# A change to a kernel

A Trainium2 kernel in raw Bass. Each change is traced through the code before it is run; then its result is given, and at the end why.

## The inputs

From the reference program:

~~~python
kernel_name = 'mk_adaln_d1_jaxref_r8_2d4b5d'
~~~

The reference program's inputs, by name, type and shape:

~~~text
L0_attn_hidden_states: float32 [4, 1024, 256]
L0_attn_w_qkv: float32 [768, 256]
L0_attn_b_qkv: float32 [768]
L0_attn_w_out: float32 [256, 256]
L0_attn_b_out: float32 [256]
L0_ffn_down_w: float32 [256, 128]
L0_ffn_down_b: float32 [128]
L0_ffn_up_w: float32 [128, 256]
L0_ffn_up_b: float32 [256]
L0_ffn_router_w: float32 [256, 8]
L0_ffn_router_b: float32 [8]
L0_ffn_shared_w1: float32 [128, 128]
L0_ffn_shared_b1: float32 [128]
L0_ffn_shared_w2: float32 [128, 128]
L0_ffn_shared_b2: float32 [128]
L0_ffn_core_w: float32 [256, 256]
L0_ffn_core_b: float32 [256]
L0_ffn_e0_w1: float32 [128, 128]
L0_ffn_e0_b1: float32 [128]
L0_ffn_e0_w2: float32 [128, 128]
L0_ffn_e0_b2: float32 [128]
L0_ffn_e1_w1: float32 [128, 256]
L0_ffn_e1_b1: float32 [256]
L0_ffn_e1_w2: float32 [256, 128]
L0_ffn_e1_b2: float32 [128]
L0_ffn_e2_w1: float32 [128, 384]
L0_ffn_e2_b1: float32 [384]
L0_ffn_e2_w2: float32 [384, 128]
L0_ffn_e2_b2: float32 [128]
L0_ffn_e3_w1: float32 [128, 512]
L0_ffn_e3_b1: float32 [512]
L0_ffn_e3_w2: float32 [512, 128]
L0_ffn_e3_b2: float32 [128]
L0_ffn_e4_w1: float32 [128, 128]
L0_ffn_e4_b1: float32 [128]
L0_ffn_e4_w2: float32 [128, 128]
L0_ffn_e4_b2: float32 [128]
L0_ffn_e5_w1: float32 [128, 256]
L0_ffn_e5_b1: float32 [256]
L0_ffn_e5_w2: float32 [256, 128]
L0_ffn_e5_b2: float32 [128]
L0_ffn_e6_w1: float32 [128, 384]
L0_ffn_e6_b1: float32 [384]
L0_ffn_e6_w2: float32 [384, 128]
L0_ffn_e6_b2: float32 [128]
L0_ffn_e7_w1: float32 [128, 512]
L0_ffn_e7_b1: float32 [512]
L0_ffn_e7_w2: float32 [512, 128]
L0_ffn_e7_b2: float32 [128]
L0_c: float32 [4, 256]
L0_wmod: float32 [256, 1536]
~~~

## The kernel

This version passes the check below. Parts that the changes do not touch are left out, as marked.

~~~python
import concourse.bass as bass
from concourse import mybir
from contextlib import ExitStack
B, S, D, L = 4, 1024, 256, 128
P = 128
DC = D // P
TB = S // P
CH = 512
HB = S // CH
NCH = B * HB
TC = CH // P
HID = [128, 256, 384, 512, 128, 256, 384, 512]
# ... lines 13 to 32 left out
NA, NPIN, NW, LAG = 4, 6, 3, 2
LATE = 4
EARLY = NCH - LATE
# ... lines 36 to 44 left out
class Chain:
    def __init__(self, eng, sem, base=0):
        self.eng, self.sem, self.base, self.n = eng, sem, base, 0
    def mark(self, ins):
        self.n += 1
        ins.then_inc(self.sem, 1)
        return self.base + self.n
    def link(self, ins):
        self.eng.wait_ge(self.sem, self.mark(ins))
# ... lines 54 to 59 left out
    def __init__(self, src, shape, turn=False, scale=1.0, hi=None, lo=None, expert=None, batch=None, dst=None):
        self.src, self.shape, self.turn, self.scale = src, shape, turn, scale
        self.hi, self.lo, self.expert, self.batch, self.dst = hi, lo, expert, batch, dst
class Norm:
    def __init__(self, keep, name):
        self.stat, self.mv = keep("stat" + name, [P, TB, 6]), keep("mv" + name, [P, TB, 2])
        self.ve, self.rstd, self.nmr = (keep(n + name, [P, TB]) for n in ("ve", "rstd", "nmr"))
def adaln_block(nc, a, out):
    ctx = ExitStack()
    with ctx:
        def keep(name, shape, dt=fp32):
            return ctx.enter_context(nc.sbuf_tensor(name, shape, dt))
        def sems(*names):
            return [ctx.enter_context(nc.semaphore(n)) for n in names]
        hf_dram = nc.dram_tensor("hf_dram", (NCH, P, DC, CH), fp32, kind="Internal").ap()
        rows_dram = nc.dram_tensor("rows_dram", (B, 4, D), fp32, kind="Internal").ap()
# ... lines 76 to 80 left out
        x_all = keep("x_all", [P, B * TB, D])
# ... lines 82 to 87 left out
        ident = keep("ident", [P, P])
# ... lines 89 to 112 left out
        bqk = keep("bqk", [P, DC])
# ... lines 114 to 119 left out
        normP, normF = Norm(keep, "P"), Norm(keep, "F")
# ... lines 121 to 129 left out
        with lists:
            pay = lists.enter_context(nc.sbuf_tensor("pay", [P, B * TB, 2, ROW], fp32))
# ... lines 132 to 134 left out
        with attn:
            def sba(name, shape, dt=fp32, stack=attn):
                return stack.enter_context(nc.sbuf_tensor(name, shape, dt))
# ... lines 138 to 141 left out
            Ah = sba("Ah", [P, DC, D], fp32r)
            Al = sba("Al", [P, DC, D], fp32r)
            Mh = sba("Mh", [P, DC, D], fp32r)
            Ml = sba("Ml", [P, DC, D], fp32r)
# ... lines 146 to 155 left out
            setup = ExitStack()
            with setup:
                wmod = sba("wmod", [P, DC, 6 * D], fp32, setup)
                wqkv = sba("wqkv", [P, 3 * DC, D], fp32, setup)
                wout = sba("wout", [P, DC, D], fp32, setup)
                woT = sba("woT", [P, DC, D], fp32, setup)
                crow = sba("crow", [B, D], fp32, setup)
                sig = sba("sig", [B, D], fp32, setup)
                scr = sba("sc_rows", [B, D], fp32, setup)
# ... lines 165 to 178 stand in the diff
            prob = sba("prob", [P, 2, S])
            pTh = sba("pTh", [P, TB, P], fp32r)
            pTl = sba("pTl", [P, TB, P], fp32r)
            fh = sba("fh", [P, DC, S], fp32r)
            fl = sba("fl", [P, DC, S], fp32r)
# ... lines 184 to 218 left out
        with first_psum:
            bank = [first_psum.enter_context(nc.psum_tensor(f"bank{k}", [P, 512], fp32)) for k in range(8)]
# ... lines 221 to 257 left out
        def row(t):
            return x_all[:, t, :]
        def chunk_rows(c):
            return slice(c * TC, (c + 1) * TC)
        def late_turn(c):
            return NT0 + c - EARLY
        def late_unit(c):
# ... lines 265 to 275 stand in the diff
         lg_ready, lt_ready, lt_read, cur_ready, rows_ps, rows_made, c_ps, c_taken, hf_stored, d_ready, e_ready, mm_ready,
         cnt_ps, pos_ready, gates_ready, pay_ready, scattered) = sems(
            "ga_in", "gv_in", "w_taken", "w_split", "z_made", "w_zeroed", "xvar_ready", "xshift_ready", "xhat_ready",
            "fvar_ready", "fshift_ready", "xhatF_ready", "turned", "fturned", "keys_ready", "hff_ready", "ht_ready", "f_ready",
            "q_ps", "qh_ready", "ql_ready", "v_ps", "vh_ready", "vl_ready", "sc_ready", "negm_ready", "p_ready", "pt_ready",
            "pth_ready", "ptl_ready", "pv_ready", "xp_ready", "x1_ready", "lg_ps", "lg_ready", "lt_ready", "lt_read",
            "cur_ready", "rows_ps", "rows_made", "c_ps", "c_taken", "hf_stored", "d_ready", "e_ready", "mm_ready", "cnt_ps",
            "pos_ready", "gates_ready", "pay_ready", "scattered")
        (row2_in, ug_in, gxh_ready, gxf_ready, core_ps, xop_ready, tin_ps, g_ready, gl_ready, pre_ps, pre_ready, al_ready,
         a_used, ysh_ready, os_ready, tout_ps, om_ready, tab_ready, xr_ready, ys_ready, yt_ps, t1_ready, yh_ready, yl_ready,
         up_ps, od_ready, dve_s, pool_s) = sems(
# ... lines 287 to 289 left out
        x_in = sems(*[f"x_in{b}" for b in range(B)])
        filled = sems(*[f"filled{q}" for q in range(B)])
        w_in, w_stored = sems("w_in0", "w_in1"), sems("w_stored0", "w_stored1")
        h_in, cg_in, gxl_ready = sems("h_in0", "h_in1"), sems("cg_in0", "cg_in1"), sems("gxl_even", "gxl_odd")
        pin_in = sems(*[f"pin_in{k}" for k in range(NPIN)])
        tl_in = sems(*[f"tl_in{k}" for k in range(NPIN)])
        w1_in = sems(*[f"w1_in{k}" for k in range(NW)])
        w2_in = sems(*[f"w2_in{k}" for k in range(NW)])
        y_sent, sent = sems("y_sent0", "y_sent1"), sems("sent0", "sent1")
        y_in = sems(*[f"y_in{k}" for k in range(NCH)])
# ... lines 300 to 302 left out
        for e in range(E):
            n = HID[e] // P
            if e == 6:
                pieces.append(Piece(span_of(a["shared_w1"]), (1, P), hi=sw1[:, 0:1, :], lo=sw1[:, 1:2, :]))
                pieces.append(Piece(span_of(a["shared_w2"]), (1, L), scale=0.1, hi=sw2[:, 0:1, :], lo=sw2[:, 1:2, :]))
            pieces.append(Piece(a[f"e{e}_w1"].rearrange("l (q n) -> l q n", n=n), (P, n), turn=True, dst=wexp[e, :, 0, :, 0:n * P]))
            pieces.append(Piece(a[f"e{e}_w2"].rearrange("(p n) l -> p n l", n=n), (n, L), expert=e, dst=wexp[e, :, 1, :, 0:n * L]))
        for b in range(B):
            pieces.append(Piece(a["core_w"].rearrange("(c p) n -> p c n", p=P), (DC, D), batch=b, dst=cg_dram[b]))
            pieces.append(Piece(span_of(a["up_w"]), (1, D), batch=b, dst=ug_dram[b]))
        out_of = [k for k, piece in enumerate(pieces) if piece.dst is not None]
# ... lines 314 to 316 left out
        EXPERT_PIECES = 1 + max(k for k, piece in enumerate(pieces) if piece.expert is not None)
# ... lines 318 to 323 left out
        def y_at(c, k):
            b, half = c // HB, c % HB
            lo = k * B * S + b * S
            return y_dram[lo:lo + S].rearrange("(p t) w -> p t w", t=TB)[:, half * TC:(half + 1) * TC, :]
        def out_at(c):
            return out[c // HB].rearrange("(p h t) d -> h p t d", h=HB, t=TC)[c % HB]
# ... lines 330 to 338 stand in the diff
                def column(dst, name, n):
                    sp.dma_start(dst, a[name].rearrange("(p n) -> p n", n=n)).then_inc(b_in, 16)
                column(b1c[:, 0:1], "shared_b1", 1)
                column(b2c[:, 0:1], "shared_b2", 1)
                column(downbc[:], "down_b", 1)
                for e in range(E):
                    n, u = HID[e] // P, FIRST_UNIT[e + 1]
                    column(b1c[:, u:u + n], f"e{e}_b1", n)
                    column(b2c[:, e + 1:e + 2], f"e{e}_b2", 1)
                load_x(1)
                def load(k):
                    if k >= 2:
                        sp.wait_ge(w_taken, k - 1)
                    sp.dma_start(staged(k), pieces[k].src).then_inc(w_in[k % 2], 16)
                    if pieces[k].batch is not None:
                        sp.dma_start(grow[:, k % 2, :], rows_dram[pieces[k].batch, 1, :].partition_broadcast(P)).then_inc(w_in[k % 2], 16)
                def store(k):
                    if pieces[k].dst is not None:
                        n = out_of.index(k)
                        wide = pieces[k].dst.shape[-1]
                        sp.wait_ge(w_split, n + 1)
                        sp.dma_start(pieces[k].dst, wst[:, n % 2, :, 0:wide].bitcast(fp32)).then_inc(w_stored[n % 2], 16)
                def fill(n):
                    q, e = n // E, n % E
                    lo = e * REGION + q * S
                    sp.dma_start(region[lo:lo + S].rearrange("(k p j) w -> p k (j w)", p=P, j=JT),
                                 zrow[:].rearrange("p j w -> p (j w)").unsqueeze(1).to_broadcast([P, S // TT, JT * ROW])
                                 ).then_inc(filled[q], 16)
                def clear(n):
                    e = CLEARED[n // 4]
                    used = HID[e] // P
                    sp.dma_start(wexp[e, :, n // 2 % 2, n % 2, used * P:].rearrange("p (j q) -> p j q", q=P),
# ... lines 371 to 378 stand in the diff
                sp.dma_start(ga_bc[:], rows_dram[:, 0, :].partition_broadcast(P)).then_inc(ga_in, 16)
                load_x(3)
                sp.wait_ge(z_made, 1)
                spare = (SPAN - DUMMY) // TT
                sp.dma_start(region[DUMMY:SPAN].rearrange("(k p j) w -> p k (j w)", p=P, j=JT),
                             zrow[:].rearrange("p j w -> p (j w)").unsqueeze(1).to_broadcast([P, spare, JT * ROW])).then_inc(filled[0], 16)
# ... lines 385 to 409 left out
                for sem in w_stored:
                    sp.wait_ge(sem, 16 * (E + B))
# ... lines 412 to 415 left out
                sp.dma_start(row2[:], rows_dram[:, 2, :].partition_broadcast(P)).then_inc(row2_in, 16)
# ... lines 417 to 477 left out
            def _(pool):
                g = nc.gpsimd
                pc = Chain(pool, pool_s)
                def root_and_shift(n, lo, hi, seen, count, made):
                    pool.wait_ge(seen, count)
                    g.tensor_scalar(n.nmr[:, lo:hi], n.mv[:, lo:hi, 0], -1.0, 0.0, ALU.mult, ALU.add)
                    pc.link(g.tensor_tensor(n.rstd[:, lo:hi], n.ve[:, lo:hi], halfneg[:, lo:hi], ALU.pow))
                    g.tensor_tensor(n.nmr[:, lo:hi], n.nmr[:, lo:hi], n.rstd[:, lo:hi], ALU.mult).then_inc(made, 1)
                pc.link(g.memset(ident[:], 0.0))
                g.affine_select(out=ident[:], in_=ident[:], compare_op=ALU.not_equal, fill=1.0,
# ... lines 488 to 493 stand in the diff
                    g.memset(j512[:, e:e + 1], float(e * TT))
                    g.memset(eoff[:, e:e + 1], float(e * REGION))
                    g.memset(base[:, e:e + 1], float(e * REGION))
                g.memset(ones2[:], 1.0)
# ... lines 498 to 504 stand in the diff
                                        base=0, pattern=[[1, E], [-1, E]], channel_multiplier=0))
                pc.link(g.memset(wtri[:], 1.0))
                pc.link(g.affine_select(out=wtri[:], in_=wtri[:], compare_op=ALU.is_gt, fill=0.0,
                                        base=0, pattern=[[1, P]], channel_multiplier=-1))
# ... lines 509 to 519 left out
                g.tensor_scalar(rwp[:, :, 0:E], rwraw[:], 1.0, 0.0, ALU.mult, ALU.add)
                pc.link(g.tensor_scalar(rwh[:, :, 0:E], rwraw[:], 1.0, 0.0, ALU.mult, ALU.add))
                g.tensor_tensor(rwp[:, :, E:2 * E], rwraw[:], rwh[:, :, 0:E].bitcast(fp32), ALU.subtract)
                for e, h in enumerate(HID):
                    g.tensor_scalar(rb_bc[:, e:e + 1], rbraw[:, e:e + 1], 1.0, -COST_LAMBDA * (2 * L * h), ALU.mult, ALU.add)
# ... lines 525 to 533 left out
                g.tensor_copy(sb1[:], b1c[:, 0:1]).then_inc(bias_split, 1)
                def split_piece(k):
                    piece = pieces[k]
                    landed = sum(16 * (1 + (p.batch is not None)) for n, p in enumerate(pieces[:k + 1]) if n % 2 == k % 2)
                    pool.wait_ge(w_in[k % 2], landed)
# ... lines 539 to 547 left out
                    hi, lo = piece.hi, piece.lo
                    if piece.dst is not None:
# ... lines 550 to 552 left out
                        hi, lo = (wst[:, n % 2, w, 0:wide].rearrange("p (x y) -> p x y", x=s0) for w in range(2))
# ... lines 554 to 560 left out
                    if piece.expert is not None:
                        for j in range(s0):
                            u = FIRST_UNIT[piece.expert + 1] + j
                            pc.link(g.tensor_scalar(wtmp[:], raw[:, j, :], a0c[:, u:u + 1], 0.0, ALU.mult, ALU.add))
                            pc.link(g.tensor_tensor(u0[:, piece.expert, :], u0[:, piece.expert, :], wtmp[:], ALU.add))
                    pool.sem_inc(w_taken, 1)
                def scatter(r, lo, hi):
# ... lines 568 to 572 left out
                    for n in range(lo, hi):
# ... lines 574 to 579 left out
                for b in range(B):
                    for t in range(TB):
                        pool.wait_ge(xhat_ready, b * TB + t + 1)
                        g.tensor_tensor(row(b * TB + t), row(b * TB + t), gv_bc[:, b, :], ALU.add).then_inc(xp_ready, 1)
                    if b == 0:
                        pool.wait_ge(a0_made, 1)
                    for k in share(b, 0):
                        split_piece(k)
# ... lines 588 to 594 stand in the diff
                        split_piece(k)
                    root_and_shift(normF, 0, TC, fvar_ready, 2 * b + 1, fshift_ready)
                    if b:
                        scatter(b - 1, TB + TC, 2 * TB)
                    for k in share(b, 2):
                        split_piece(k)
                    root_and_shift(normF, TC, TB, fvar_ready, 2 * b + 2, fshift_ready)
# ... lines 602 to 604 left out
                def add_rows(n):
# ... lines 606 to 608 left out
                    pair = x_all[:, 2 * n:2 * n + 2, :]
                    g.tensor_tensor(pair, pair, row2[:, b:b + 1, :].to_broadcast([P, 2, D]), ALU.add).then_inc(xr_ready, 1)
# ... lines 611 to 629 left out
                for s in range(NCH):
                    pool.wait_ge(y_in[s], 32)
                    g.tensor_tensor(ybuf[:, s, 0], ybuf[:, s, 0], ybuf[:, s, 1], ALU.add).then_inc(ys_ready, 1)
            @block.scalar
            def _(act):
                sa = nc.scalar.activation
                act.dma_start(crow[:], a["c"]).then_inc(c_in, 16)
                act.dma_start(wout[:], a["w_out"].rearrange("(c p) o -> p c o", p=P)).then_inc(wo_in, 16)
                def column(dst, src):
                    act.dma_start(dst, src.rearrange("(c p o) -> p c o", p=P, o=1),
# ... lines 640 to 654 stand in the diff
                    act.wait_ge(fshift_ready, 2 * f + half + 1)
                    for t in range(half * TC, (half + 1) * TC):
                        normalise(normF, t, row(f * TB + t), xhatF_ready)
                def modulate_keys(p, half):
                    if half == 0:
                        act.wait_ge(cur_ready, 2 * p + 1)
                    for c in range(DC):
                        n = 2 * half + c
                        act.wait_ge(turned, p * 4 + n + 1)
                        sa(quad[n], quad[n], ACT.Identity, scale=cur[:, 0, 1, c:c + 1],
                           bias=cur[:, 0, 0, c:c + 1]).then_inc(keys_ready, 1)
                def modulate_ffn(f, half, bank_of):
                    i = f * HB + half
                    if half == 0:
                        act.wait_ge(cur_ready, 2 * f + 2)
# ... lines 670 to 672 left out
                    for c in range(DC):
                        act.wait_ge(fturned, f * 4 + 2 * half + c + 1)
                        last = sa(hff[:, c, :], bank_of(c), ACT.Identity, scale=cur[:, 1, 1, c:c + 1], bias=cur[:, 1, 0, c:c + 1])
# ... lines 676 to 681 left out
                def queries_high(p, n):
                    half, c = n // 2, n % 2
                    act.wait_ge(q_ps, p * 4 + n + 1)
                    sa(qh[:, c, half * CH:(half + 1) * CH], quad[n], ACT.Identity, bias=bqk[:, c:c + 1]).then_inc(qh_ready, 1)
                def values_high(p, n):
                    act.wait_ge(v_ps, p * 4 + n + 1)
                    sa(vh[:, 2 * n:2 * n + 2, :].rearrange("p t d -> p (t d)"), vbank[n], ACT.Copy).then_inc(vh_ready, 1)
                def logits(f, half, src):
# ... lines 690 to 692 left out
                    sa(lg[:], src[0:2 * E, :], ACT.Copy).then_inc(lg_ready, 1)
                def double_rows(f, half):
                    act.wait_ge(rows_made, f * TB + (half + 1) * TC)
                    tiles = slice(f * TB + half * TC, f * TB + (half + 1) * TC)
                    sa(pay[:, tiles, 1, 0:L], pay[:, tiles, 0, 0:L], ACT.Copy).then_inc(pay_ready, 1)
                def route_tanh(r, part):
                    _, lo, hi = ROUTES[r]
                    act.wait_ge(d_ready, 2 * r + part + 1)
                    dst = d8[:, lo:hi, :] if part == 0 else dp[:, lo:hi]
                    sa(dst, dst, ACT.Tanh, scale=0.5).then_inc(e_ready, 1)
# ... lines 703 to 708 left out
                def tiles(b):
                    routed, more = b > 0, b + 1 < B
                    softmax(b, 0)
                    for t in range(TB):
                        for n, (high, low, src) in enumerate(turned_halves):
                            act.wait_ge(pt_ready, 2 * (b * TB + t) + n + 1)
                            sa(high, src, ACT.Copy).then_inc(pth_ready, 1)
# ... lines 716 to 723 left out
                        if more and t in (5, 6):
                            normalise_next(b + 1, (t - 5) * TC, (t - 4) * TC)
# ... lines 726 to 730 left out
                def boundary(f):
# ... lines 732 to 735 left out
                    values_high(p, 0)
                    values_high(p, 1)
                    normalise_ffn(f, 1)
                    values_high(p, 2)
                    logits(f, 0, quad[0])
# ... lines 741 to 753 stand in the diff
                sa(a0c[:], b1c[:], ACT.Gelu).then_inc(a0_made, 1)
                for b in range(B):
                    tiles(b)
                    if b + 1 < B:
                        boundary(b)
                def gelu_both(n):
# ... lines 760 to 762 left out
                    sa(gh[:, n % 2, :], tin_bank(n), ACT.Gelu, bias=downbc[:])
                    sa(tin_bank(n), tin_bank(n), ACT.Gelu, bias=downbc[:]).then_inc(g_ready, 1)
                def gelu_x(c):
# ... lines 766 to 768 left out
                    sa(gxh[:, c % 2], hin[:, c % 2], ACT.Gelu).then_inc(gxh_ready, 1)
                    sa(hin[:, c % 2], hin[:, c % 2], ACT.Gelu).then_inc(gxf_ready, 1)
                def hidden(m, bias):
# ... lines 772 to 774 left out
                    sa(ah[:, m % NA, :], pre_bank(m), ACT.Gelu, bias=bias)
                    sa(pre_bank(m), pre_bank(m), ACT.Gelu, bias=bias).then_inc(pre_ready, 1)
                def shared_out(c):
                    act.wait_ge(a_used, (c if c < EARLY else late_unit(c)) + 1)
                    sa(ysh[:, c, :], acc_a[:], ACT.Identity, bias=call[:]).then_inc(ysh_ready, 1)
                modulate_ffn(B - 1, 0, lambda c: quad[2 + c])
                gelu_x(0)
                act.wait_ge(bias_split, 1)
# ... lines 783 to 795 left out
                for sem in w_stored:
                    act.wait_ge(sem, 16 * (E + B))
# ... lines 798 to 814 left out
                def gelu_in(n):
                    act.wait_ge(tin_ps, n + 1)
                    sa(tin_bank(n), tin_bank(n), ACT.Gelu, bias=downbc[:]).then_inc(g_ready, 1)
# ... lines 818 to 834 left out
                for s in range(NCH):
# ... lines 836 to 840 left out
                    sa(gh[:, s % 2, :], sum_bank(s), ACT.Copy).then_inc(yh_ready, 1)
            @block.vector
            def _(dve):
# ... lines 844 to 848 left out
                v.tensor_tensor(scr[:], crow[:], sig[:], ALU.mult).then_inc(sc_made, 1)
                dve.wait_ge(sc_turned, 1)
                v.tensor_copy(scT[:].rearrange("p k b -> p (k b)"), bank[6][:, 0:DC * B]).then_inc(scT_made, 1)
                def aggregate(n, lo, hi, sem):
                    for t in range(lo, hi):
                        last = v.bn_aggr(n.mv[:, t, :], n.stat[:, t, :])
                    dc.link(last)
                    v.tensor_scalar(n.ve[:, lo:hi], n.mv[:, lo:hi, 1], LN_EPS, None, ALU.add).then_inc(sem, 1)
                def split_keys(p, half):
                    for c in range(DC):
                        n = 2 * half + c
                        cols = slice(half * CH, (half + 1) * CH)
                        dve.wait_ge(keys_ready, p * 4 + n + 1)
                        dc.link(v.tensor_copy(hTh[:, c, cols], quad[n]))
                        v.tensor_tensor(hTl[:, c, cols], quad[n], hTh[:, c, cols].bitcast(fp32),
                                        ALU.subtract).then_inc(ht_ready, 1)
                def queries_low(p, n):
                    half, c = n // 2, n % 2
                    cols = slice(half * CH, (half + 1) * CH)
                    dve.wait_ge(qh_ready, p * 4 + n + 1)
                    v.scalar_tensor_tensor(ql[:, c, cols], quad[n], bqk[:, c:c + 1], qh[:, c, cols].bitcast(fp32),
                                           ALU.add, ALU.subtract).then_inc(ql_ready, 1)
                def values_low(p, n):
                    dve.wait_ge(vh_ready, p * 4 + n + 1)
                    pair = slice(2 * n, 2 * n + 2)
                    v.tensor_tensor(vl[:, pair, :].rearrange("p t d -> p (t d)"), vbank[n],
                                    vh[:, pair, :].rearrange("p t d -> p (t d)").bitcast(fp32), ALU.subtract).then_inc(vl_ready, 1)
                def row_max(b, t):
                    dve.wait_ge(sc_ready, b * TB + t + 1)
                    dc.link(v.reduce_max(mx[:, t:t + 1], sc[:, t % 2, :], AX))
# ... lines 879 to 934 stand in the diff
                def residual(b, t):
                    dve.wait_ge(pv_ready, b * TB + t + 1)
                    dc.link(v.reciprocal(rinv[:, t:t + 1], rsum[:, t:t + 1]))
                    dc.link(v.scalar_tensor_tensor(ot[:], ob[t % 2][:, 0:D], rinv[:, t:t + 1], ga_bc[:, b, :], ALU.mult, ALU.mult))
                    v.tensor_tensor(row(b * TB + t), ot[:], row(b * TB + t), ALU.add).then_inc(x1_ready, 1)
                def stats1(b, t):
                    dve.wait_ge(x1_ready, b * TB + t + 1)
                    return v.bn_stats(normF.stat[:, t, :], row(b * TB + t))
                def split_ffn(f, half):
                    cols = slice(half * CH, (half + 1) * CH)
# ... lines 945 to 949 left out
                def take_rows(f, j, src):
                    dve.wait_ge(rows_ps, f * TB + j + 2)
                    v.reduce_sum(pay[:, f * TB + j:f * TB + j + 2, 0, 0:L], src.rearrange("p (t w l) -> p t l w", t=2, w=2),
                                 AX).then_inc(rows_made, 2)
                def take_logits(r):
                    b, lo, hi = ROUTES[r]
                    dve.wait_ge(lt_ready, HB * b + hi // TC)
                    v.tensor_copy(lt[:, lo:hi, :].rearrange("p t e -> p (t e)"), ob[0][:, lo * 2 * E:hi * 2 * E]).then_inc(lt_read, 1)
                def route(r, part):
                    b, lo, hi = ROUTES[r]
# ... lines 960 to 962 left out
                    if part == 0:
# ... lines 964 to 969 left out
                        v.tensor_tensor(d8[:, some], m8[:, some], m8[:, some, 0:1].to_broadcast(every), ALU.subtract).then_inc(d_ready, 1)
# ... lines 971 to 978 left out
                        v.tensor_tensor(mm_rows[:, 0:n, :], k01[:, some, 0, :], k01[:, some, 1, :], ALU.add).then_inc(mm_ready, 1)
                    elif part == 1:
# ... lines 981 to 987 left out
                        v.tensor_tensor(dp[:, some], dp[:, some], ssum[:, some], ALU.mult).then_inc(d_ready, 1)
                    else:
                        dve.wait_ge(e_ready, r * 2 + 2)
                        v.tensor_scalar(pay[:, tiles, 0, GATE], dp[:, some], -0.5, 0.5, ALU.mult, ALU.add)
                        v.tensor_scalar(pay[:, tiles, 1, GATE], dp[:, some], 0.5, 0.5, ALU.mult, ALU.add).then_inc(gates_ready, 1)
                def place_rows(r):
                    b, lo, hi = ROUTES[r]
# ... lines 995 to 1003 left out
                def tiles(b):
                    routed, more = b > 0, b + 1 < B
                    for t in range(TB):
                        for n, (high, low, src) in enumerate(turned_halves):
                            dve.wait_ge(pth_ready, 2 * (b * TB + t) + n + 1)
                            v.tensor_tensor(low, src, high.bitcast(fp32), ALU.subtract).then_inc(ptl_ready, 1)
# ... lines 1010 to 1031 left out
                        if more and t < 4:
                            if t == 0:
                                dve.wait_ge(x_in[b + 1], 16)
# ... lines 1035 to 1039 left out
                        if t == 4:
                            v.tensor_copy(cur[:, 1], modc[:, b, 2:4, :]).then_inc(cur_ready, 1)
                            if more:
                                v.tensor_copy(cur[:, 0], modc[:, b + 1, 0:2, :]).then_inc(cur_ready, 1)
# ... lines 1044 to 1087 left out
                def core_out(c, n):
                    dve.wait_ge(core_ps, 2 * c + n + 1)
                    pair = x_all[:, c * TC + 2 * n:c * TC + 2 * n + 2, :].rearrange("p t d -> p (t d)")
                    v.tensor_tensor(pair, pre[:, 1 + n, :], pair, ALU.add).then_inc(xop_ready, 1)
# ... lines 1092 to 1150 left out
                def tile_sum(i):
# ... lines 1152 to 1154 left out
                    v.tensor_scalar(os[:, i % 2, :], acc_bank(EARLY + i), tl[:, i % NPIN, QU:QU + 1], None, ALU.add).then_inc(os_ready, 1)
                def tile_out(i):
# ... lines 1157 to 1159 left out
                    v.tensor_tensor(ysb[:, i % 2], tout[:], pin[:, i % NPIN, :, GATE:GATE + 1].to_broadcast([P, JT, P]),
                                    ALU.mult).then_inc(om_ready, 1)
# ... lines 1162 to 1179 left out
                def sum_in(s):
                    dve.wait_ge(yt_ps, s + 1)
                    dve.wait_ge(ysh_ready, NCH)
                    v.tensor_tensor(sum_bank(s), sum_bank(s), ysh[:, ORDER[s], :], ALU.add).then_inc(t1_ready, 1)
# ... lines 1184 to 1186 left out
                def last_out(s):
# ... lines 1188 to 1192 left out
                    v.tensor_tensor(od[:, s % 2].rearrange("p t d -> p (t d)"), up_banks(s),
                                    x_all[:, chunk_rows(ORDER[s]), :].rearrange("p t d -> p (t d)"), ALU.add).then_inc(od_ready, 1)
# ... lines 1195 to 1203 left out
                        sum_low(s + 2)
            @block.tensor
            def _(pe):
                mm = nc.tensor.matmul
                def pair(dst, lhs, rhs):
# ... lines 1209 to 1219 stand in the diff
                def turn(src, dst, seen, count, sem):
                    for c in range(DC):
                        for t in range(TC):
                            if c == 0:
                                pe.wait_ge(seen, count - TC + t + 1)
                            last = nc.tensor.transpose(dst[c][:, t * P:(t + 1) * P], src[:, t, c * P:(c + 1) * P], ident[:])
                        last.then_inc(sem, 1)
                def turn_keys(p, half):
                    turn(xhat[:, half * TC:(half + 1) * TC, :], quad[2 * half:2 * half + 2], xhat_ready,
                         p * TB + (half + 1) * TC, turned)
                def turn_ffn(f, half, dst):
                    turn(xhat[:, half * TC:(half + 1) * TC, :], dst, xhatF_ready, f * TB + (half + 1) * TC, fturned)
                def queries(p, half):
                    pe.wait_ge(ht_ready, p * 4 + 2 * half + 2)
                    for c in range(DC):
                        for k in range(DC):
                            last = matmul3(nc, quad[2 * half + c], (Ah[:, k, c * P:(c + 1) * P], Al[:, k, c * P:(c + 1) * P]),
                                           ht(k, slice(half * CH, (half + 1) * CH)), k == 0, k == DC - 1)
                        last.then_inc(q_ps, 1)
                def values(p, n):
                    for j in range(2):
                        t = 2 * n + j
                        for k in range(DC):
                            last = matmul3(nc, vbank[n][:, j * D:(j + 1) * D], ht(k, slice(t * P, (t + 1) * P)),
                                           (Mh[:, k, :], Ml[:, k, :]), k == 0, k == DC - 1)
                    last.then_inc(v_ps, 1)
# ... lines 1246 to 1266 left out
                def rows(f, j, dst):
                    for n in range(2):
                        cols = slice((j + n) * P, (j + n + 1) * P)
                        for k in range(DC):
                            both = drow[:, k].rearrange("p w l -> p (w l)")
                            mm(dst[:, n * 2 * L:(n + 1) * 2 * L], fh[:, k, cols], both, start=(k == 0), stop=False)
                            last = mm(dst[:, n * 2 * L:(n + 1) * 2 * L], fl[:, k, cols], both, start=False, stop=(k == DC - 1))
                    last.then_inc(rows_ps, 2)
                def count_rows(r):
                    pe.wait_ge(mm_ready, r + 1)
                    pe.wait_ge(lt_read, r + 2)
                    flat, dst = mm_rows[:].rearrange("p t e -> p (t e)"), cnt.rearrange("p t e -> p (t e)")
                    mm(dst, tri[:], flat, start=True, stop=False)
                    for t in range(1, TB + 1):
                        last = mm(dst[:, t * E:], one[:], flat[:, 0:(TB + 1 - t) * E], start=False, stop=(t == TB))
# ... lines 1282 to 1284 left out
                for oc in range(DC):
                    for jc in range(DC):
                        last = nc.tensor.transpose(bank[4 + oc][:, jc * P:(jc + 1) * P], wout[:, jc, oc * P:(oc + 1) * P], ident[:])
                    last.then_inc(wo_turned, 1)
                pe.wait_ge(sc_made, 1)
# ... lines 1290 to 1329 stand in the diff
                pe.wait_ge(ql_ready, 4)
                scores(0, 1)
                def tiles(b):
                    routed, more = b > 0, b + 1 < B
                    for t in range(TB):
# ... lines 1335 to 1339 left out
                        for k in range(TB):
                            last = nc.tensor.transpose(ptp[:, k * P:(k + 1) * P], prob[:, t % 2, k * P:(k + 1) * P], ident[:])
                            if k % TC == TC - 1:
# ... lines 1343 to 1364 left out
                        for k in range(TB):
                            if k % TC == 0:
                                pe.wait_ge(ptl_ready, 2 * (b * TB + t) + k // TC + 1)
# ... lines 1368 to 1397 left out
                def turn_in(n):
# ... lines 1399 to 1408 left out
                    for j in range(TC):
                        src = pin[:, (n - EARLY) % NPIN, j, 0:L] if tile else pay[:, c * TC + j, 0, 0:L]
# ... lines 1411 to 1617 left out
~~~

## The check

Each version is built for the chip and then run in the instruction-level simulator with its race detector on. The run must end, and the outputs must be finite and agree with the reference within bounds. A version can fail by a data race, a semaphore race, a deadlock, NaN or inf, wrong values, a read of memory that it has not written, or a refusal by the build. The simulator fills memory that was never written with NaN and refuses most reads of bytes that still belong to an earlier tile.

## Change 1, to the kernel above

~~~diff
--- before.py
+++ after.py
@@ -165,14 +165,13 @@
                 scT = sba("scT", [P, DC, B], fp32, setup)
                 bqc = sba("bqc", [P, DC, 1], fp32, setup)
                 bvc = sba("bvc", [P, DC, 1], fp32, setup)
-                boc = sba("boc", [P, DC, 1], fp32, setup)
-                upc = sba("upc", [P, DC, 1], fp32, setup)
-                coc = sba("coc", [P, DC, 1], fp32, setup)
-                gsgn = sba("gsgn", [P, 2 * DC * B], fp32, setup)
-                gabs = sba("gabs", [P, 2 * DC * B], fp32, setup)
-                gcol = sba("gcol", [P, B, 4, DC], fp32, setup)
-                bvo = sba("bvo", [P, DC], fp32, setup)
-                grows = sba("grows", [B * 4 * DC, P], fp32, setup)
+                bv4 = sba("bv4", [P, DC, B], fp32, setup)
+                modrow = sba("modrow", [B, 2 * D], fp32, setup)
+                bob = sba("bob", [B, D], fp32, setup)
+                upb = sba("upb", [B, D], fp32, setup)
+                coreb = sba("coreb", [B, D], fp32, setup)
+                gsgn = sba("gsgn", [B, 2 * D], fp32, setup)
+                gates_row = sba("gates_row", [B, 4, D], fp32, setup)
                 rwraw = sba("rwraw", [P, DC, E], fp32, setup)
                 rbraw = sba("rbraw", [P, E], fp32, setup)
                 wtri = sba("wtri", [P, P], fp32, setup)
@@ -265,11 +264,12 @@
             return M1 + c - EARLY
         ROUTES = [(b, 0, TB) for b in range(B - 1)] + [(B - 1, 0, TC), (B - 1, TC, TB)]
         (c_in, wo_in, wq_in, wmod_in, cols_in, rw_in, b_in, id_made, sig_made, sc_made, sc_turned, scT_made,
-         wo_turned, woT_made, foldA_ps, foldM_ps, fold_made, modA_ps, modB_made, modB_ps, gate_ps, gcol_made, gcol_turned,
-         grows_made, rows_stored, a0_made, bias_split) = sems(
+         wo_turned, woT_made, fold_ps, fold_made, mod_ps, small_made, gate_ps, gates_made, row_ps,
+         modrow_made, wmodA_in, x0b_in, rows_in, rows_stored, a0_made, bias_split) = sems(
             "c_in", "wo_in", "wq_in", "wmod_in", "cols_in", "rw_in", "b_in", "id_made", "sig_made", "sc_made",
-            "sc_turned", "scT_made", "wo_turned", "woT_made", "foldA_ps", "foldM_ps", "fold_made", "modA_ps", "modB_made",
-            "modB_ps", "gate_ps", "gcol_made", "gcol_turned", "grows_made", "rows_stored", "a0_made", "bias_split")
+            "sc_turned", "scT_made", "wo_turned", "woT_made", "fold_ps", "fold_made", "mod_ps", "small_made",
+            "gate_ps", "gates_made", "row_ps", "modrow_made", "wmodA_in", "x0b_in", "rows_in",
+            "rows_stored", "a0_made", "bias_split")
         (ga_in, gv_in, w_taken, w_split, z_made, w_zeroed, xvar_ready, xshift_ready, xhat_ready, fvar_ready, fshift_ready,
          xhatF_ready, turned, fturned, keys_ready, hff_ready, ht_ready, f_ready, q_ps, qh_ready, ql_ready, v_ps, vh_ready,
          vl_ready, sc_ready, negm_ready, p_ready, pt_ready, pth_ready, ptl_ready, pv_ready, xp_ready, x1_ready, lg_ps,
@@ -330,9 +330,12 @@
         with nc.Block() as block:
             @block.sync
             def _(sp):
-                sp.dma_start(x_all[:, 0:TB, :], a["x"][0].rearrange("(p t) d -> p t d", t=TB)).then_inc(x_in[0], 16)
+                x0, wm = a["x"][0].rearrange("(p t) d -> p t d", t=TB), a["wmod"].rearrange("(c p) n -> p c n", p=P)
+                sp.dma_start(x_all[:, 0:TC, :], x0[:, 0:TC]).then_inc(x_in[0], 16)
+                sp.dma_start(wmod[:, :, 0:2 * D], wm[:, :, 0:2 * D]).then_inc(wmodA_in, 16)
+                sp.dma_start(x_all[:, TC:TB, :], x0[:, TC:TB]).then_inc(x0b_in, 16)
                 sp.dma_start(wqkv[:], a["w_qkv"].rearrange("(c p) i -> p c i", p=P)).then_inc(wq_in, 16)
-                sp.dma_start(wmod[:], a["wmod"].rearrange("(c p) n -> p c n", p=P)).then_inc(wmod_in, 16)
+                sp.dma_start(wmod[:, :, 2 * D:], wm[:, :, 2 * D:]).then_inc(wmod_in, 16)
                 def load_x(b):
                     sp.dma_start(x_all[:, b * TB:(b + 1) * TB, :],
                                  a["x"][b].rearrange("(p t) d -> p t d", t=TB)).then_inc(x_in[b], 16)
@@ -371,8 +374,8 @@
                                  zeros[:].unsqueeze(1).to_broadcast([P, QU - used, P])).then_inc(w_zeroed, 16)
                 load(0)
                 load(1)
-                sp.wait_ge(grows_made, 1)
-                sp.dma_start(rows_dram.rearrange("b n (k p) -> (b n k) p", p=P), grows[:]).then_inc(rows_stored, 16)
+                sp.wait_ge(gates_made, 1)
+                sp.dma_start(rows_dram, gates_row[:]).then_inc(rows_stored, 16)
                 load_x(2)
                 sp.wait_ge(rows_stored, 16)
                 sp.dma_start(gv_bc[:], rows_dram[:, 3, :].partition_broadcast(P)).then_inc(gv_in, 16)
@@ -488,6 +491,8 @@
                                 base=0, pattern=[[-1, P]], channel_multiplier=1).then_inc(id_made, 1)
                 pool.dma_start(rwraw[:], a["router_w"].rearrange("(c p) e -> p c e", p=P)).then_inc(rw_in, 16)
                 pool.dma_start(rbraw[:], a["router_b"].partition_broadcast(P)).then_inc(rw_in, 16)
+                for dst, name in ((bob, "b_out"), (upb, "up_b"), (coreb, "core_b")):
+                    pool.dma_start(dst[:], a[name].partition_broadcast(B)).then_inc(rows_in, 16)
                 pc.link(g.memset(halfneg[:], -0.5))
                 for e in range(E):
                     g.memset(iota8[:, e:e + 1], float(e))
@@ -498,7 +503,8 @@
                 g.memset(mm_rows[:], 0.0)
                 g.memset(one[:], 1.0)
                 pc.link(g.memset(tail[:], 0.0))
-                root_and_shift(normP, 0, TB, xvar_ready, 1, xshift_ready)
+                root_and_shift(normP, 0, TC, xvar_ready, 1, xshift_ready)
+                root_and_shift(normP, TC, TB, xvar_ready, 2, xshift_ready)
                 pc.link(g.memset(pay[:, :, :, GATE:ROW], 0.0))
                 pc.link(g.memset(upto[:], 1.0))
                 pc.link(g.affine_select(out=upto[:], in_=upto[:], compare_op=ALU.is_ge, fill=0.0,
@@ -588,7 +594,7 @@
                     if b:
                         scatter(b - 1, 0, TB)
                     if b + 1 < B:
-                        root_and_shift(normP, 0, TB, xvar_ready, b + 2, xshift_ready)
+                        root_and_shift(normP, 0, TB, xvar_ready, b + 3, xshift_ready)
                     if b:
                         scatter(b - 1, TB, TB + TC)
                     for k in share(b, 1):
@@ -640,15 +646,12 @@
                                   allow_slow_non_contiguous=True).then_inc(cols_in, 16)
                 column(bqc[:], a["b_qkv"][0:D])
                 column(bvc[:], a["b_qkv"][2 * D:3 * D])
-                column(boc[:], a["b_out"])
-                column(upc[:], a["up_b"])
-                column(coc[:], a["core_b"])
                 act.wait_ge(c_in, 16)
                 sa(sig[:], crow[:], ACT.Exp, scale=-1.0).then_inc(sig_made, 1)
                 def normalise(n, t, src, sem):
                     sa(xhat[:, t, :], src, ACT.Identity, scale=n.rstd[:, t:t + 1], bias=n.nmr[:, t:t + 1]).then_inc(sem, 1)
                 def normalise_next(p, lo, hi):
-                    act.wait_ge(xshift_ready, p + 1)
+                    act.wait_ge(xshift_ready, p + 2 if p else hi // TC)
                     for t in range(lo, hi):
                         normalise(normP, t, row(p * TB + t), xhat_ready)
                 def normalise_ffn(f, half):
@@ -741,13 +744,18 @@
                     modulate_ffn(f, 1, lambda c: quad[2 + c])
                     values_high(p, 3)
                     logits(f, 1, ptp_half[0])
-                normalise_next(0, 0, TB)
+                act.wait_ge(row_ps, 1)
+                sa(modrow[:], bank[6][0:B, :], ACT.Copy).then_inc(modrow_made, 1)
+                normalise_next(0, 0, TC)
+                normalise_next(0, TC, TB)
                 modulate_keys(0, 0)
                 modulate_keys(0, 1)
-                act.wait_ge(gcol_turned, 1)
-                sa(grows[:], bank[7][0:B * 4 * DC, P:2 * P], ACT.Copy).then_inc(grows_made, 1)
+                act.wait_ge(small_made, 1)
                 for n in range(4):
                     queries_high(0, n)
+                act.wait_ge(row_ps, 2)
+                act.wait_ge(mod_ps, 1)
+                sa(modrow[:], bank[6][0:B, :], ACT.Copy).then_inc(modrow_made, 1)
                 for n in range(4):
                     values_high(0, n)
                 act.wait_ge(b_in, 16 * (3 + 2 * E))
@@ -879,56 +887,56 @@
                     v.tensor_scalar(negm[:, t:t + 1], mx[:, t:t + 1], -SCORE_SCALE, None, ALU.mult).then_inc(negm_ready, 1)
                 def fold(n, hi, lo, src, sem):
                     for k in range(DC):
-                        dve.wait_ge(sem, k + 1)
+                        dve.wait_ge(sem, n * DC + k + 1)
                         dc.link(v.tensor_copy(hi[:, k, :], src[k][:, 0:D]))
                         v.tensor_tensor(lo[:, k, :], src[k][:, 0:D], hi[:, k, :].bitcast(fp32), ALU.subtract).then_inc(fold_made, 1)
                 def columns_read(n, lo, sem):
-                    dve.wait_ge(sem, 1)
+                    dve.wait_ge(sem, n + 1)
                     for w in (0, 1):
                         for k in range(DC):
-                            src = bank[6][:, lo + (w * DC + k) * B:lo + (w * DC + k + 1) * B]
+                            src = bank[7][:, lo + (w * DC + k) * B:lo + (w * DC + k + 1) * B]
                             last = v.tensor_scalar(modc[:, :, 2 * n + w, k], src, float(w), None, ALU.add)
                     dc.link(last)
                 def gates():
                     dve.wait_ge(gate_ps, 1)
-                    dve.wait_ge(cols_in, 16 * 5)
-                    src = bank[7][:, 0:2 * DC * B]
+                    both, src = gates_row[:, 0:2, :].rearrange("b n d -> b (n d)"), bank[6][0:B, :]
+                    v.tensor_copy(bqk[:], bank[7][:, 8:8 + DC]).then_inc(small_made, 1)
                     v.tensor_scalar(gsgn[:], src, 0.0, 2.0, ALU.is_ge, ALU.mult)
-                    dc.link(v.tensor_scalar(gabs[:], src, -1.0, 0.25, ALU.mult, ALU.max))
-                    dc.link(v.tensor_tensor(gabs[:], src, gabs[:], ALU.max))
+                    dc.link(v.tensor_scalar(both, src, -1.0, 0.25, ALU.mult, ALU.max))
+                    dc.link(v.tensor_tensor(both, src, both, ALU.max))
                     dc.link(v.tensor_scalar(gsgn[:], gsgn[:], -1.0, None, ALU.add))
-                    v.tensor_tensor(bvo[:], bank[7][:, 16:16 + DC], boc[:].rearrange("p k o -> p (k o)"), ALU.add)
-                    v.tensor_tensor(upc[:], upc[:], coc[:], ALU.add)
-                    v.tensor_copy(bqk[:], bank[7][:, 18:18 + DC])
-                    by = [P, B, DC]
-                    for n in range(2):
-                        part = slice(n * DC * B, (n + 1) * DC * B)
-                        last = v.tensor_tensor(gcol[:, :, n, :], gabs[:, part].rearrange("p (k b) -> p b k", b=B),
-                                               gsgn[:, part].rearrange("p (k b) -> p b k", b=B), ALU.mult)
-                    dc.link(last)
-                    v.tensor_tensor(gcol[:, :, 2, :], gcol[:, :, 1, :], upc[:].rearrange("p k o -> p o k").to_broadcast(by), ALU.mult)
-                    v.tensor_tensor(gcol[:, :, 3, :], gcol[:, :, 0, :], bvo[:].unsqueeze(1).to_broadcast(by), ALU.mult).then_inc(gcol_made, 1)
+                    v.tensor_tensor(both, both, gsgn[:], ALU.mult)
+                    dve.wait_ge(rows_in, 16 * 3)
+                    v.tensor_tensor(gates_row[:, 2, :], upb[:], coreb[:], ALU.add)
+                    dc.link(v.tensor_tensor(gates_row[:, 3, :], bank[7][0:B, D:2 * D], bob[:], ALU.add))
+                    v.tensor_tensor(gates_row[:, 2, :], gates_row[:, 2, :], gates_row[:, 1, :], ALU.mult)
+                    v.tensor_tensor(gates_row[:, 3, :], gates_row[:, 3, :], gates_row[:, 0, :], ALU.mult).then_inc(gates_made, 1)
                 for k in range(DC):
                     dve.wait_ge(wo_turned, k + 1)
                     v.tensor_copy(woT[:, k, :], bank[4 + k][:, 0:D]).then_inc(woT_made, 1)
-                dve.wait_ge(x_in[0], 16)
-                for t in range(TB):
-                    last = v.bn_stats(normP.stat[:, t, :], row(t))
-                dc.link(last)
-                aggregate(normP, 0, TB, xvar_ready)
-                fold(0, Ah, Al, bank[2:4], foldA_ps)
-                columns_read(0, 16, modA_ps)
+                dve.wait_ge(cols_in, 32)
+                v.tensor_copy(bv4[:], bvc[:].to_broadcast([P, DC, B])).then_inc(woT_made, 1)
+                for half, landed in enumerate((x_in[0], x0b_in)):
+                    dve.wait_ge(landed, 16)
+                    for t in range(half * TC, (half + 1) * TC):
+                        last = v.bn_stats(normP.stat[:, t, :], row(t))
+                    dc.link(last)
+                    aggregate(normP, half * TC, (half + 1) * TC, xvar_ready)
+                fold(0, Ah, Al, bank[2:4], fold_ps)
+                columns_read(0, 16, mod_ps)
                 v.tensor_copy(cur[:, 0], modc[:, 0, 0:2, :]).then_inc(cur_ready, 1)
                 split_keys(0, 0)
+                split_keys(0, 1)
                 gates()
-                split_keys(0, 1)
-                fold(1, Mh, Ml, bank[4:6], foldM_ps)
-                columns_read(1, 32, modB_ps)
-                dve.sem_inc(modB_made, 1)
+                fold(1, Mh, Ml, bank[4:6], fold_ps)
                 for n in range(4):
                     queries_low(0, n)
-                for n in range(4):
-                    values_low(0, n)
+                values_low(0, 0)
+                values_low(0, 1)
+                columns_read(1, 32, mod_ps)
+                dve.sem_inc(small_made, 1)
+                values_low(0, 2)
+                values_low(0, 3)
                 row_max(0, 0)
                 row_max(0, 1)
                 dve.sem_inc(lt_read, 1)
@@ -1209,11 +1217,13 @@
                     for o in range(DC):
                         last = mm(dst, lhs(o), rhs(o), start=(o == 0), stop=(o == DC - 1))
                     return last
-                def columns(lo, where, segs):
-                    for w, seg in enumerate(segs):
-                        for k in range(DC):
-                            last = pair(where[:, lo + (w * DC + k) * B:lo + (w * DC + k + 1) * B],
-                                        lambda o: wmod[:, o, seg * D + k * P:seg * D + (k + 1) * P], lambda o: scT[:, o, :])
+                def mod_rows(lo):
+                    for o in range(DC):
+                        last = mm(bank[6][0:B, :], scT[:, o, :], wmod[:, o, lo:lo + 2 * D], start=(o == 0), stop=(o == DC - 1))
+                    return last
+                def turn_rows(lo):
+                    for n in range(2 * DC):
+                        last = nc.tensor.transpose(bank[7][:, lo + n * B:lo + (n + 1) * B], modrow[:, n * P:(n + 1) * P], ident[0:B, 0:B])
                     return last
                 def ht(c, cols):
                     return hTh[:, c, cols], hTl[:, c, cols]
@@ -1290,40 +1300,41 @@
                 for k in range(DC):
                     last = nc.tensor.transpose(bank[6][:, k * B:(k + 1) * B], scr[:, k * P:(k + 1) * P], ident[0:B, 0:B])
                 last.then_inc(sc_turned, 1)
+                pe.wait_ge(scT_made, 1)
+                pe.wait_ge(wmodA_in, 16)
+                mod_rows(0).then_inc(row_ps, 1)
                 pe.wait_ge(wq_in, 16)
                 for k in range(DC):
                     pair(bank[2 + k][:, 0:D], lambda o: wqkv[:, o, k * P:(k + 1) * P],
-                         lambda o: wqkv[:, DC + o, :]).then_inc(foldA_ps, 1)
-                pe.wait_ge(scT_made, 1)
+                         lambda o: wqkv[:, DC + o, :]).then_inc(fold_ps, 1)
+                pe.wait_ge(modrow_made, 1)
+                turn_rows(16).then_inc(mod_ps, 1)
+                turn_keys(0, 0)
                 pe.wait_ge(wmod_in, 16)
-                columns(16, bank[6], (0, 1)).then_inc(modA_ps, 1)
-                turn_keys(0, 0)
-                pe.wait_ge(woT_made, DC)
-                pe.wait_ge(cols_in, 16 * 5)
-                columns(0, bank[7], (2, 5))
-                for k in range(DC):
-                    pair(bank[7][:, 16 + k:17 + k], lambda o: woT[:, o, k * P:(k + 1) * P], lambda o: bvc[:, o, :])
-                for k in range(DC):
-                    last = pair(bank[7][:, 18 + k:19 + k], lambda o: wqkv[:, DC + o, k * P:(k + 1) * P], lambda o: bqc[:, o, :])
-                last.then_inc(gate_ps, 1)
+                for n, seg in enumerate((2, 5)):
+                    pair(bank[6][0:B, n * D:(n + 1) * D], lambda o: scT[:, o, :], lambda o: wmod[:, o, seg * D:(seg + 1) * D])
                 pe.wait_ge(fold_made, DC)
                 turn_keys(0, 1)
+                pe.wait_ge(woT_made, DC + 1)
+                pe.wait_ge(cur_ready, 1)
+                pair(bank[7][0:B, D:2 * D], lambda o: bv4[:, o, :], lambda o: woT[:, o, :])
+                for k in range(DC):
+                    last = pair(bank[7][:, 8 + k:9 + k], lambda o: wqkv[:, DC + o, k * P:(k + 1) * P], lambda o: bqc[:, o, :])
+                last.then_inc(gate_ps, 1)
                 for k in range(DC):
                     pair(bank[4 + k][:, 0:D], lambda o: wqkv[:, 2 * DC + o, k * P:(k + 1) * P],
-                         lambda o: woT[:, o, :]).then_inc(foldM_ps, 1)
-                pe.wait_ge(cur_ready, 1)
-                columns(32, bank[6], (3, 4)).then_inc(modB_ps, 1)
-                pe.wait_ge(gcol_made, 1)
-                nc.tensor.transpose(bank[7][0:B * 4 * DC, P:2 * P], gcol[:].rearrange("p b n k -> p (b n k)"),
-                                    ident[:]).then_inc(gcol_turned, 1)
+                         lambda o: woT[:, o, :]).then_inc(fold_ps, 1)
                 queries(0, 0)
                 queries(0, 1)
+                pe.wait_ge(gates_made, 1)
+                mod_rows(3 * D).then_inc(row_ps, 1)
                 pe.wait_ge(fold_made, 2 * DC)
                 values(0, 0)
                 values(0, 1)
-                pe.wait_ge(modB_made, 1)
+                pe.wait_ge(modrow_made, 2)
+                turn_rows(32).then_inc(mod_ps, 1)
                 values(0, 2)
-                pe.wait_ge(grows_made, 1)
+                pe.wait_ge(small_made, 2)
                 values(0, 3)
                 pe.wait_ge(ql_ready, 2)
                 scores(0, 0)
~~~

### Trace

1. The hunks, in order.
- Setup buffers: `boc`, `upc`, `coc`, `gabs`, `gcol`, `bvo`, `grows` go. `bv4`, `modrow`, `bob`, `upb`, `coreb`, `gates_row` arrive, and `gsgn` becomes [4, 512].
- Semaphores: per-stage names merge into `fold_ps` and `mod_ps`, and others, `small_made` and `row_ps` among them, are added.
- SP: the x[0] load splits into halves on `x_in[0]` and `x0b_in`; `wmod` splits on `wmodA_in` and `wmod_in`; the store now reads `gates_row`.
- Pool: three bias DMAs on `rows_in`; `root_and_shift` runs in halves; the later count is `b + 3`.
- ACT: three columns go; the `xshift_ready` count changes; two `modrow` copies read bank 6; waits use `small_made`.
- DVE: row-wise `gates`, `bv4`, halved statistics, bank 7 in `columns_read`, new order.
- PE: `mod_rows` into bank 6, `turn_rows` into bank 7, new order.

2. Semaphore names. The tuple holds 12 + 9 + 7 = 28 names; the strings are 10 + 8 + 7 + 3 = 28, in the same order. The net growth is one semaphore.

3. Norm counts. The first batch makes `xvar_ready` 1 and 2, and Pool waits 1 and 2, giving `xshift_ready` 1 and 2. ACT waits `hi // TC`, which is 4//4 = 1 and 8//4 = 2. For b = 0 in the loop, Pool waits 3 and ACT waits p + 2 = 3; for b = 2, Pool waits 5 and ACT (p = 3) waits 5. The later `aggregate` call is in left-out lines; one increment per batch fits the old count as well as the new. Each half of x is awaited by DVE before `bn_stats` through `(x_in[0], x0b_in)`, so later readers of rows 4..7 inherit the order through `xvar_ready`.

4. Bank 6 by time. The transposed `scr` is read by DVE before `scT_made`. `mod_rows(0)` writes [0:4, 0:512], exactly 2 KiB, and raises `row_ps` to 1. ACT copies it, making `modrow_made` 1, which PE awaits before `turn_rows(16)`, so the gate pairs come after that read. Does the second pair's `start` harm the first? By the Trainium skill's PSUM page, `first_mm` clears bits and not data, and the first group is already finished. `gates` reads after `gate_ps`; PE waits `gates_made` 1 before `mod_rows(3 * D)`. ACT reads again at `row_ps` 2, and `modrow_made` 2 precedes `values(0, 2)`. No overlap remains.

5. Bank 7 by time. `turn_rows(16)` writes columns 16..31 and raises `mod_ps` to 1. DVE reads, links, and raises `cur_ready`; PE waits `cur_ready` 1 before writing [0:4, 256:512] and columns 8, 9. `gates` reads both before its last instruction raises `gates_made`. `turn_rows(32)` comes after that wait. `columns_read(1, 32, mod_ps)` waits 2 and links; `small_made` 2 precedes `values(0, 3)`. Which bank `vbank[n]` is stands in a left-out line; the old waits fit banks 4 to 7.

6. `modrow` write-after-read: the second copy waits `act.wait_ge(mod_ps, 1)`, so the first transposes have read it. Columns n*128 map to n = w*DC + k, which is the index DVE uses; `lo` = 3D gives segments 3 and 4, as before.

7. Removed `cols_in` waits on PE. `bqc` and `bvc` are now the only two columns, total 32. DVE waits 32 before `bv4`, whose increment makes `woT_made` 3, and PE waits `DC + 1` = 3 before reading `bv4` and `bqc`. Both columns have landed by then.

8. Gate arithmetic. `both` = max(-g, 0.25), then max(g, both); sign is 2*(g>=0) - 1. Rows 0 and 1 are segments 2 and 5. Row 2 = (up + core)*row 1; row 3 = (bv·wo + b_out)*row 0, and the contraction of `bv4` with `woT` sums the same index as the old column form. Is `both` settled before the last products? The link on the row 3 add comes later on the same engine, and VectorE is strict FIFO, so the unlinked product ahead of it is done. Each two-tensor op has one PSUM input, partitions start at 0, and dtypes are fp32. `rows_in` counts three DMAs, 48, before `upb`, `coreb`, `bob` are read.

9. Deadlock walk. PE reaches `turn_keys(0, 1)` needing `fold_made` 2 and xhat 5..8; DVE's `fold(0)` needs only `fold_ps` 1, 2. DVE's `split_keys(0, 1)` needs ACT's keys 3, 4, which need `turned` 3, 4 from that call. PE then waits `cur_ready` 1, already raised before `split_keys(0, 0)`. `gate_ps` follows, then `gates`, then `small_made` 1 lets ACT's `queries_high` run. `fold(1)` waits 3 and 4. PE runs queries, waits `gates_made`, raises `row_ps` 2; ACT has finished `queries_high` and copies; PE runs values 0 and 1 and passes `modrow_made` 2. DVE's `values_low(0, 0)` and `(0, 1)` need only `v_ps` 1, 2 and ACT; `columns_read(1)` then gets `mod_ps` 2; `small_made` 2 frees `values(0, 3)`. The chain has no cycle.

10. `small_made` gets both increments from DVE, the second after a link, so no wait can be met by a different one. `fold_ps`, `mod_ps` and `row_ps` are all raised by PE alone, and `modrow_made` by ACT alone.

11. Space and reuse. Removed bytes per partition: 24 + 64 + 64 + 128 + 8 + 512 = 800. Added: 32 + 2048 + 3*1024 + 2048 + 4096 = 11296. The setup stack grows by 10496 to roughly 37.5 KB, and `prob` to `fl` reuse 32768 of the same bytes after its scope. Does a reused buffer get written too early? `prob` lies over `wmod`, whose last reader `mod_rows(3 * D)` precedes `scores` on PE. `fl` covers `modrow`, `bob`, `upb`, `coreb`, all read before the first tile. `gates_row`, `rwraw` and `wtri` now fall past `fl`, beside buffers in left-out lines 184 onward; neither their first write nor the total can be formed here.

12. SP store: `rows_dram` is (B, 4, D) and `gates_row` is [B, 4, D]; shapes match, and the later broadcasts wait `rows_stored` 16 as before.

13. Forecast: every printed handover closes. The riskiest new access is the second `modrow` and bank 6 round, closed by `pe.wait_ge(gates_made, 1)` and `act.wait_ge(mod_ps, 1)`. What stays open is the 10 KB of growth: reuse past `fl`, or a lack of space. On the printed lines the version should pass.

Verdict before the run: it passes the check (chance of passing: 70 in 100).

### Result

The version passed the check. It also gave the right result on a Trainium2 chip.

## Why change 1 passed

A near version failed with a data race:

~~~text
RaceCondition: Single-core race (core 0)
READ(bqk) without proper synchronization with prior op WRITE(bqk) which is DVE instruction #44, but this READ is only synchronized with DVE instructions through #38.
Prior Instruction I-3596 : DVE TensorCopy out=[dt.float32@bqk_set:[[2, 128], [1, 2]]] in=[dt.float32@bank7_set+8:[[512, 128], [1, 2]]] 
Current Instruction I-2443 : ACT Activation wait:S[q_ps]>=1 out=[dt.float32r@qh_set:[[2048, 128], [1, 512]]] in=[dt.float32@sc_set:[[2048, 128], [1, 512]], dt.float32@bqk_set:[[2, 128], [1, 1]], 1, 0] func=ActivationFunctionType.Identity  update:S[qh_ready]++1
~~~

From that version to this one (the hunks that bear on the fault; 3 others are left out):

~~~diff
--- before.py
+++ after.py
@@ -751,4 +751,5 @@
                 modulate_keys(0, 0)
                 modulate_keys(0, 1)
+                act.wait_ge(small_made, 1)
                 for n in range(4):
                     queries_high(0, n)
@@ -900,6 +901,6 @@
                     dve.wait_ge(gate_ps, 1)
                     both, src = gates_row[:, 0:2, :].rearrange("b n d -> b (n d)"), bank[6][0:B, :]
+                    v.tensor_copy(bqk[:], bank[7][:, 8:8 + DC]).then_inc(small_made, 1)
                     v.tensor_scalar(gsgn[:], src, 0.0, 2.0, ALU.is_ge, ALU.mult)
-                    v.tensor_copy(bqk[:], bank[7][:, 8:8 + DC])
                     dc.link(v.tensor_scalar(both, src, -1.0, 0.25, ALU.mult, ALU.max))
                     dc.link(v.tensor_tensor(both, src, both, ALU.max))
~~~

The easiest place to break was `bqk`. DVE writes it in `gates()`, and ACT reads it as the bias in `queries_high`. In the starting kernel ACT was ordered behind that write by `act.wait_ge(gcol_turned, 1)`: PE raised `gcol_turned` after `pe.wait_ge(gcol_made, 1)`, which came from DVE behind the `bqk` copy. Change 1 removes that chain.

The near version put nothing in its place. ACT waited only for `q_ps`. PE raises it in `queries`, which waits on `ht_ready` from `split_keys`, and DVE issues that before `gates()`. PE's `gates_made` wait comes after both `queries` calls, too late to help. The message names the pair: WRITE(bqk) is DVE #44, and ACT's read with `wait:S[q_ps]>=1` is ordered only through #38, likely the last increment of `split_keys(0, 0)`, since `queries(0, 0)` waits for `ht_ready` 2; the four instructions of `split_keys(0, 1)` and the first `gsgn` operation then lead to #44.

This version hangs `.then_inc(small_made, 1)` on the copy itself and adds `act.wait_ge(small_made, 1)` before `queries_high`. The second increment, from `dve.sem_inc(small_made, 1)`, comes later on the same engine after the link in `columns_read`, so it cannot satisfy the first wait early. The rule comes from the message and from the language of semaphores: a cross-engine read needs a wait that covers the write. The near version was not run on a chip as far as is printed.

The trace in hindsight. The forecast was right. Step 9 came closest to the deciding line, with "`small_made` 1 lets ACT's `queries_high` run", and step 10 showed both increments come from DVE. Neither named the `bqk` read or listed the removed `gcol_turned` wait, and step 13 called the `modrow` and bank 6 round the riskiest access.

Step 8 is false in "Each two-tensor op has one PSUM input": of the six in `gates`, two (the max and the row 3 add) have one and four have none. Legality stands.

The sums 800, 11296 and 10496 recount correctly. Step 5 on `vbank` and step 11 on space and reuse past `fl` rested on left-out lines; the pass settles them for this build.

To carry over. When a change removes a handover between engines, list every buffer that handover ordered, small constants such as a bias included, and find for each the new wait that covers its write.
